# Conditioned transformer block: attention, gated MLP, generated adapter, layer norm

A Trainium2 kernel in raw Bass, and a series of changes to it. Each change is traced through the code, then its result is given.

The activations stay in SBUF as x, [128, 2, 4096], and pass through the phases prologue, layer0, attention, swiglu and adapter_and_norm before they are stored to out. Each phase gives every engine its own program. Most of these programs run through `pipeline`, in which one step handles several tiles at different lags, with the first and last steps unrolled and a loop between them. Many matrix products are built from high and low parts, accumulated in PSUM banks and evacuated by ScalarE or VectorE, while GpSimdE does elementwise work in SBUF. Within a phase, semaphores order the engines: a producer adds to a count as an instruction completes, and a consumer waits for a count, mostly computed from the tile index.

## The kernel

This version passes the check below. Parts that the changes do not touch are left out, as marked.

~~~python
from contextlib import ExitStack
import concourse.bass as bass
from concourse import mybir
FP32 = mybir.dt.float32
FP32R = mybir.dt.float32r
BF16 = mybir.dt.bfloat16
ALU = mybir.AluOpType
ACT = mybir.ActivationFunctionType
AX = mybir.AxisListType
P = 128
B, L, D, C = 64, 64, 256, 64
T = B * L
DH = D // P
FF = 1024
FC = FF // P
HEADS, HD = 16, 16
BN = 128
EPS = 1e-6
LN_EPS = 1e-5
ROUND = 1.5 * 2.0 ** 23
NORM, GAMMA1, BETA1, ALPHA1, GAMMA2, BETA2, ALPHA2, TAR = range(8)
NV = 8
# ... lines 23 to 29 left out
RING = 2
GEN_K = C + 2
GEN_N = BN * D // 2
GEN_W = 512
SPLITS = ((0, 0), (0, 1), (1, 0))
# ... lines 35 to 37 left out
    def live(self, lag):
        return not isinstance(self.t, int) or 0 <= self.t - lag < self.n
# ... lines 40 to 43 left out
    def at(self, lag):
        return self.t - lag if lag else self.t
    def turn(self, lag, ring):
        return (self.t - lag - self.slot(lag, ring)) // ring + 1
    def slot(self, lag, ring):
        return (self.k - lag) % ring
def pipeline(eng, n, lags, unroll, body):
    first = max(unroll, lags + 1)
    turns = (n - first) // unroll
    for t in range(first):
        body(Step(t, t % unroll, n))
    with eng.Fori(0, turns) as i:
        for k in range(first, first + unroll):
            body(Step(i * unroll + k, k % unroll, n))
    for t in range(first + turns * unroll, n + lags):
        body(Step(t, t % unroll, n))
def wait(eng, sem, count):
    if not isinstance(count, int) or count > 0:
        eng.wait_ge(sem, count)
def hold(eng, passed):
    eng.sem_inc(passed, 1)
def program(nc, io, out, stop=9):
    with ExitStack() as ctx:
        def sb(name, shape, dt=FP32, c=ctx):
            return c.enter_context(nc.sbuf_tensor(name, shape, dt))
        bank = [ctx.enter_context(nc.psum_tensor(f"bank{i}", [P, 512], FP32)) for i in range(8)]
# ... lines 70 to 83 left out
        core["mlp_sems"] = {n: ctx.enter_context(nc.semaphore("m_" + n)) for n in "xn_done h_done h_hi_done h_ready".split()}
        core["att_in"] = core["mlp_in"][:].rearrange("p h t -> p (h t)")[:, 0:DH * GT1].rearrange("p (h t) -> p h t", h=DH)
        core["att_parts"] = [[parts[0][:].rearrange("p h (b c l) -> p h b c l", c=2, l=L)] for parts in core["mlp_parts"]]
        core["att_sems"] = {n: ctx.enter_context(nc.semaphore("att_" + n)) for n in
# ... lines 88 to 96 left out
        adapter_w = nc.dram_tensor("adapter_w", [P, 2 * GEN_N], FP32, kind="Internal").ap()
        core["x_slot"] = sb("x_slot", [P, DH, GT3])
        core["x_slot_done"] = ctx.enter_context(nc.semaphore("x_slot_done"))
        slots = [sb("wd_slots", [P, RING, DH, GB3, BN]),
                 sb("wu_slots", [P, RING, DH, GB3, BN])]
        slot_loaded = [[ctx.enter_context(nc.semaphore(f"{w}_loaded{i}")) for i in range(RING)] for w in ("wd", "wu")]
# ... lines 103 to 107 left out
V_OUTB, V_BD, V_BU, V_LNW, V_LNB, V_LINB, V_EVEN, V_ODD = 0, 2, 3, 5, 7, 9, 11, 12
V_WW, V_ZERO = 13, 15
def prologue(nc, io, core, bank, up, downq):
    NCH = 8
    CH = T // NCH
    UP = 2 * FF // 4
    x, cond, vecs, wscale = core["x"], core["cond"], core["vecs"], core["wscale"]
    with ExitStack() as c:
        def sb(name, shape, dt=FP32):
            return c.enter_context(nc.sbuf_tensor(name, shape, dt))
        def sem(name):
            return c.enter_context(nc.semaphore(name))
# ... lines 120 to 135 left out
        def _(sp):
            sp.dma_start(cond_t[:], io["cond_t"]).then_inc(loaded_small, 16)
            sp.dma_start(cond_w[:], io["cond_w"]).then_inc(loaded_small, 16)
            sp.dma_start(vecs[:, 0:13], io["vecs"]).then_inc(loaded_small, 16)
            sp.dma_start(core["ident"][:], io["ident"]).then_inc(loaded_small, 16)
            for i in range(NCH):
                sp.dma_start(x[:, :, i * CH:(i + 1) * CH], io["x_t"][:, :, i * CH:(i + 1) * CH]).then_inc(loaded_x[i], 16)
                if i < 4:
                    sp.dma_start(up_f[:, :, i * UP:(i + 1) * UP], io["up_t"][:, :, i * UP:(i + 1) * UP]).then_inc(loaded_up[i], 16)
                if i == 4:
                    sp.dma_start(down_f[:], io["down_t"]).then_inc(loaded_down, 16)
        @block.gpsimd
        def _(pool):
            nc.gpsimd.memset(core["ones"][:], 1.0).then_inc(pool_done, 1)
            for i in range(NCH):
                pool.wait_ge(squares, i + 1)
                if i >= 2:
                    pool.wait_ge(squares_used, i - 1)
                nc.gpsimd.tensor_tensor(sq_sum[:, i % 2, :], sq[:, i % 2, 0, :], sq[:, i % 2, 1, :], ALU.add).then_inc(squares_summed, 1)
        @block.tensor
        def _(pe):
            pe.wait_ge(loaded_small, 64)
            for v in range(NV):
                for h in range(DH):
                    at = ((v % 4) * DH + h) * B
                    last = nc.tensor.matmul(bank[v // 4][:, at:at + B], cond_w[:, v * D + h * P:v * D + (h + 1) * P],
                                            cond_t[:], start=True, stop=True)
            last.then_inc(cond_ready, 1)
            pe.wait_ge(pool_done, 1)
            for i in range(NCH):
                pe.wait_ge(squares_summed, i + 1)
                for s in range(CH // P):
                    t = i * (CH // P) + s
                    last = nc.tensor.matmul(bank[2][:, t:t + 1], sq_sum[:, i % 2, s * P:(s + 1) * P],
                                            core["ones"][:, 0:1], start=True, stop=True)
                last.then_inc(squares_used, 1)
                if i == 5:
                    pe.wait_ge(down_sum, 1)
                    nc.tensor.matmul(bank[3][:, 0:1], core["ones"][:], wscale[:, 0:1], start=True, stop=True).then_inc(down_total, 1)
        @block.scalar
        def _(act):
            for i in range(NCH):
                act.wait_ge(loaded_x[i], 16)
                if i >= 2:
                    act.wait_ge(squares_summed, i - 1)
                nc.scalar.activation(sq[:, i % 2, :, :], x[:, :, i * CH:(i + 1) * CH], ACT.Square).then_inc(squares, 1)
                if i < 4:
                    act.wait_ge(loaded_up[i], 16)
# ... lines 184 to 198 left out
        def _(ve):
# ... lines 200 to 220 left out
            ve.wait_ge(dve, n[0])
            nc.vector.tensor_reduce(wscale[:, 0:1], down_f[:], AX.X, ALU.add, apply_absolute_value=True).then_inc(down_sum, 1)
            ve.wait_ge(down_total, 1)
            chained(nc.vector.tensor_scalar(wscale[:, 1:2], bank[3][:, 0:1], 1.0 / (D * FF), 1e-5, ALU.mult, ALU.max))
# ... lines 225 to 231 left out
def attention_rstd(nc, act, core, t):
    S = core["att_sems"]
# ... lines 234 to 238 left out
def attention_input(nc, pool, core, t, k, part):
    x, cond, stat, h, S = core["x"], core["cond"], core["stat"], core["att_in"], core["att_sems"]
    hi, lo = (parts[k] for parts in core["att_parts"])
    hb = h[:].rearrange("p h (b l) -> p h b l", b=GB1)
    def of_batches(v):
        return cond[:, v, :, bass.ds(t * GB1, GB1)].unsqueeze(3).to_broadcast([P, DH, GB1, L])
    if part == 0:
        pool.wait_ge(S["rstd_done"], t + 1)
        wait(pool, S["h_ready"], t)
        nc.gpsimd.tensor_tensor(h[:], x[:, :, bass.ds(t * GT1, GT1)], stat[:, bass.ds(t * GT1, GT1)].unsqueeze(1).to_broadcast([P, DH, GT1]),
                                ALU.mult).then_inc(S["xn_done"], 1)
    elif part == 1:
        pool.wait_ge(S["xn_done"], 2 * t + 1)
        nc.gpsimd.tensor_tensor(hb, hb, of_batches(GAMMA1), ALU.mult).then_inc(S["xn_done"], 1)
        pool.wait_ge(S["xn_done"], 2 * t + 2)
        nc.gpsimd.tensor_tensor(hb, hb, of_batches(BETA1), ALU.add).then_inc(S["h_done"], 1)
    else:
        pool.wait_ge(S["h_hi_done"], t + 1)
        nc.gpsimd.tensor_tensor(doubled(lo), h[:].rearrange("p h (b l) -> p (h b) l", l=L).unsqueeze(2).to_broadcast([P, DH * GB1, 2, L]),
                                doubled(hi).bitcast(FP32), ALU.subtract).then_inc(S["h_ready"], 1)
def attention_input_high(nc, act, core, t, k):
    S = core["att_sems"]
# ... lines 261 to 263 left out
def layer0(nc, io, core, bank, up, downq):
    N = T // P
    BT = P // L
    x, cond, stat, wscale = core["x"], core["cond"], core["stat"], core["wscale"]
    WCH = W1 // N
    with ExitStack() as c:
        def sb(name, shape, dt=FP32):
            return c.enter_context(nc.sbuf_tensor(name, shape, dt))
        def sem(name):
            return c.enter_context(nc.semaphore(name))
# ... lines 274 to 297 left out
        def _(sp):
            def body(s):
                wait(sp, w1_lo_done, s.at(3))
                sp.dma_start(stage[:, s.slot(0, 4), :], io["w1_t"][:, bass.ds(s.at(0) * WCH, WCH)]).then_inc(
                    stage_loaded[s.slot(0, 4)], 16)
            pipeline(sp, N, 0, 4, body)
# ... lines 304 to 318 left out
            def body(s):
                if s.live(0):
                    split_tile(s)
                if s.live(2):
                    part = bass.ds(s.at(2) * WCH, WCH)
                    pool.wait_ge(w1_hi_done, s.at(2) + 1)
                    nc.gpsimd.tensor_tensor(core["w1"][1][:, part], stage[:, s.slot(2, 4), :],
                                            core["w1"][0][:, part].bitcast(FP32), ALU.subtract).then_inc(w1_lo_done, 1)
                if s.live(3):
                    k = s.slot(3, 2)
                    pool.wait_ge(sq_done, s.at(3) + 1)
                    wait(pool, ss_ready, s.at(4))
                    nc.gpsimd.tensor_tensor(sq_sum[:, k], sq[:, k, 0], sq[:, k, 1], ALU.add).then_inc(sq_sum_done, 1)
                if s.last(1):
                    attention_input(nc, pool, core, 0, 0, 0)
                    attention_input(nc, pool, core, 0, 0, 1)
                if s.last(2):
                    attention_input(nc, pool, core, 0, 0, 2)
# ... lines 337 to 423 left out
        def _(ve):
            def body(s):
# ... lines 426 to 434 left out
                if s.live(0):
                    t, k = s.at(0), s.slot(0, 2)
                    wait(ve, round_done, s.at(1))
                    for j in range(2):
                        ve.wait_ge(gelu_done, 2 * t + j + 1)
                        nc.vector.scalar_tensor_tensor(out=h[:, k, j * 512:(j + 1) * 512], in0=bank[2 * j][:, :],
                                                       scalar=core["rstd0"][:, bass.ds(t, 1)], in1=gelu[:, j, :],
                                                       op0=ALU.mult, op1=ALU.mult).then_inc(h_done, 1)
                    m = small[:, s.slot(0, 4), :]
                    ve.wait_ge(h_done, 2 * t + 2)
                    wait(ve, y_done, s.at(3))
                    nc.vector.tensor_reduce(m[:, 0:1], h[:, k], AX.X, ALU.max, apply_absolute_value=True).then_inc(small_step, 1)
                    ve.wait_ge(small_step, 4 * t + 1)
                    nc.vector.tensor_scalar(m[:, 1:2], m[:, 0:1], 1e-5, 1.0 / 127.0, ALU.max, ALU.mult).then_inc(small_step, 1)
                    ve.wait_ge(small_step, 4 * t + 2)
                    nc.vector.reciprocal(m[:, 2:3], m[:, 1:2]).then_inc(small_step, 1)
                    nc.vector.tensor_scalar(m[:, 3:4], m[:, 0:1], 1e-5, wscale[:, 0:1], ALU.max, ALU.mult).then_inc(small_step, 1)
                if s.live(4):
                    ve.wait_ge(ss_ready, s.at(4) + 1)
                    nc.vector.tensor_copy(stat[:, bass.ds(s.at(4) * P, P)], ss_ps).then_inc(ss_done, 1)
            pipeline(ve, N, 4, 4, body)
def store(nc, core, bank, out, stop):
    with ExitStack() as c:
        def sem(name):
            return c.enter_context(nc.semaphore(name))
# ... lines 460 to 462 left out
        def _(sp):
            sp.dma_start(out, core["x"][:]).then_inc(stored, 16)
            sp.wait_ge(stored, 16)
def mlp_input(nc, pool, core, t, k):
    x, cond, stat, h, S = core["x"], core["cond"], core["stat"], core["mlp_in"], core["mlp_sems"]
    hi, lo = (parts[k] for parts in core["mlp_parts"])
    hb = h[:].rearrange("p h (b l) -> p h b l", b=GB3)
    def of_batches(v):
        return cond[:, v, :, bass.ds(t * GB3, GB3)].unsqueeze(3).to_broadcast([P, DH, GB3, L])
    wait(pool, S["h_ready"], t)
    nc.gpsimd.tensor_tensor(h[:], x[:, :, bass.ds(t * GT3, GT3)], stat[:, bass.ds(t * GT3, GT3)].unsqueeze(1).to_broadcast([P, DH, GT3]),
                            ALU.mult).then_inc(S["xn_done"], 1)
    pool.wait_ge(S["xn_done"], 2 * t + 1)
    nc.gpsimd.tensor_tensor(hb, hb, of_batches(GAMMA2), ALU.mult).then_inc(S["xn_done"], 1)
    pool.wait_ge(S["xn_done"], 2 * t + 2)
    nc.gpsimd.tensor_tensor(hb, hb, of_batches(BETA2), ALU.add).then_inc(S["h_done"], 1)
    pool.wait_ge(S["h_hi_done"], t + 1)
    nc.gpsimd.tensor_tensor(lo[:], h[:], hi[:].bitcast(FP32), ALU.subtract).then_inc(S["h_ready"], 1)
def mlp_input_high(nc, act, core, t, k):
    S = core["mlp_sems"]
    act.wait_ge(S["h_done"], t + 1)
    nc.scalar.activation(core["mlp_parts"][0][k][:], core["mlp_in"][:], ACT.Copy).then_inc(S["h_hi_done"], 1)
def attention(nc, io, core, bank):
    GT = 256
    GB = GT // L
    N = T // GT
    UNITS = 4
    SCALE = (HEADS / D) ** 0.5
    x, cond, stat, vecs, wscale = core["x"], core["cond"], core["stat"], core["vecs"], core["wscale"]
    w1 = core["w1"]
    with ExitStack() as c:
        def sb(name, shape, dt=FP32):
            return c.enter_context(nc.sbuf_tensor(name, shape, dt))
        def sem(name):
            return c.enter_context(nc.semaphore(name))
# ... lines 498 to 500 left out
        qs = sb("q_sb", [P, 2, 2, GT])
        ks = sb("k_sb", [P, 2, 2, GB, 2, L])
        vs = sb("v_sb", [P, 2, GB, D])
        vmask = sb("vmask", [P, 2 * D])
        p = sb("p_sb", [P, UNITS, 512])
        pt = sb("pt_sb", [P, 2, UNITS, 4, P])
        mx, rsum, rec = sb("mx", [P, 2, 8]), sb("rsum", [P, 2, 8]), sb("rec", [P, 2, 8])
        ot = [sb("ot_hi", [P, 2, GT], FP32R), sb("ot_lo", [P, 2, GT], FP32R)]
        ya = sb("y_alpha", [P, DH, GT])
        sq = sb("sq1", [P, DH, GT])
        o_ps = bank[7][:, :].rearrange("p (c t) -> p c t", c=2)
        names = ("q_ready q_done k_ready k_done v_ready v_done "
                 "s_ready max_done sub_done exp_done sum_done rec_done norm_done pt_ready pt_done pv_ready ot_hi_done "
                 "ot_done o_ready ya_done x_done sq_done ss_ready ss_ln_done ss_done mask_loaded").split()
        S = {n: sem("a_" + n) for n in names} | core["att_sems"]
        block = c.enter_context(nc.Block())
        def unit(s, r, back):
            lag = 2 if r >= back else 3
            j = (r - back) % UNITS
            return s.live(lag), s.at(lag) * UNITS + j, j
        def batches(ap):
            return ap.rearrange("p h (b l) -> p h b l", b=GB)
        def of_batches(v, s, lag):
            return cond[:, v, :, bass.ds(s.at(lag) * GB, GB)].unsqueeze(3).to_broadcast([P, DH, GB, L])
        @block.sync
        def _(sp):
            sp.dma_start(vmask[:], io["vmask"]).then_inc(S["mask_loaded"], 16)
        @block.gpsimd
        def _(pool):
            def normalise(s, r):
                live, u, j = unit(s, r, 1)
                if live:
                    pool.wait_ge(S["rec_done"], u + 1)
                    pu = p[:, j, :].rearrange("p (a k) -> p a k", a=8)
                    nc.gpsimd.tensor_tensor(pu, pu, rec[:, j % 2, :].unsqueeze(2).to_broadcast([P, 8, L]),
                                            ALU.mult).then_inc(S["norm_done"], 1)
            def body(s):
                normalise(s, 0)
                make = s.live(0) and not s.first()
                if make:
                    attention_input(nc, pool, core, s.at(0), s.slot(0, 2), 0)
                normalise(s, 1)
                if make:
                    attention_input(nc, pool, core, s.at(0), s.slot(0, 2), 1)
                normalise(s, 2)
                normalise(s, 3)
                if make:
                    wait(pool, S["v_ready"], 2 * s.at(1) if s.live(2) else 0)
                    attention_input(nc, pool, core, s.at(0), s.slot(0, 2), 2)
            pipeline(pool, N, 5, 2, body)
            pool.wait_ge(S["x_done"], 2)
            pool.wait_ge(S["ss_ln_done"], 2)
            pool.wait_ge(S["h_ready"], N)
            mlp_input(nc, pool, core, 0, 0)
        @block.tensor
        def _(pe):
            def project(s, w, ps, out_ready):
                k = s.slot(1, 2)
                for m in range(2):
                    for n, (a, b) in enumerate(SPLITS):
                        for d in range(DH):
                            last = nc.tensor.matmul(ps[:, m * GT:(m + 1) * GT],
                                                    w1[a][:, w + d * D + m * P:w + d * D + (m + 1) * P], h[b][k][:, d, :, 0, :],
                                                    start=n == d == 0, stop=n == 2 and d == DH - 1)
                last.then_inc(S[out_ready], 1)
            def queries(s):
                if s.live(1):
                    pe.wait_ge(S["h_ready"], s.at(1) + 1)
                    wait(pe, S["v_done"], 2 * s.at(2) + 1 if s.live(2) else 0)
                    project(s, W1_Q, bank[5], "q_ready")
# ... lines 571 to 574 left out
            def values(s, half):
                if not s.live(2):
                    return
                k = s.slot(2, 2)
                pe.wait_ge(S["q_done" if half == 0 else "k_done"], s.at(2) + 1)
                for m in range(2):
                    for n, (a, b) in enumerate(SPLITS):
                        for d in range(DH):
                            last = nc.tensor.matmul(bank[5 + half][:, m * D:(m + 1) * D], h[a][k][:, d, 2 * half + m, :, :],
                                                    w1[b][:, W1_V + d * D:W1_V + (d + 1) * D],
                                                    start=n == d == 0, stop=n == 2 and d == DH - 1)
                last.then_inc(S["v_ready"], 1)
            def scores(s, r):
                if not s.live(2):
                    return
                k, u = s.slot(2, 2), s.at(2) * UNITS + r
                if r == 0:
                    pe.wait_ge(S["k_done"], s.at(2) + 1)
                    pe.wait_ge(S["q_done"], s.at(2) + 1)
                wait(pe, S["sub_done"], u - 1)
                rows = slice(32 * r, 32 * r + 32)
                for pair in range(2):
                    for m in range(2):
                        at = (pair * 2 + m) * P
                        for member in range(2):
                            b = pair * 2 + member
                            last = nc.tensor.matmul(bank[r % 2][L * member:L * (member + 1), at:at + P],
                                                    qs[rows, k, m, b * L:(b + 1) * L],
                                                    ks[rows, k, m, b, :, :], start=True, stop=True)
                last.then_inc(S["s_ready"], 1)
            def transposes(s, r):
                live, u, j = unit(s, r, 3)
                if not live:
                    return
                pe.wait_ge(S["norm_done"], u + 1)
                wait(pe, S["pt_done"], u - 1)
                for n in range(4):
                    last = nc.tensor.transpose(bank[2 + j % 2][:, n * P:(n + 1) * P], p[:, j, n * P:(n + 1) * P], core["ident"][:])
                last.then_inc(S["pt_ready"], 1)
            def weighted_values(s):
# ... lines 615 to 618 left out
                pe.wait_ge(S["v_done"], 2 * s.at(3) + 2)
                wait(pe, S["ot_done"], s.at(3))
                for pair in range(2):
                    for m in range(2):
                        for member in range(2):
                            b = pair * 2 + member
                            for j in range(UNITS):
                                head = (m * 4 + j) * 32
                                last = nc.tensor.matmul(o_ps[32 * j:32 * j + 32, m, b * L:(b + 1) * L],
                                                        vs[:, k, b, head:head + 32],
                                                        pt[:, k, j, pair * 2 + m, member * L:(member + 1) * L],
                                                        start=True, stop=True)
                last.then_inc(S["pv_ready"], 1)
            def squares(s):
                if s.live(5):
                    pe.wait_ge(S["sq_done"], s.at(5) + 1)
                    pe.wait_ge(S["ya_done"], s.at(5) + 1)
                    for d in range(DH):
                        last = nc.tensor.matmul(bank[4][:, 0:GT], core["ones"][:], sq[:, d, :], start=d == 0, stop=d == DH - 1)
                    last.then_inc(S["ss_ready"], 1)
            def output(s):
                if s.live(4):
                    pe.wait_ge(S["ot_done"], s.at(4) + 1)
                    wait(pe, S["ss_done"], s.at(5) + 1 if s.live(5) else 0)
                    for m in range(DH):
                        for n, (a, b) in enumerate(SPLITS):
                            for d in range(2):
                                last = nc.tensor.matmul(bank[4][:, m * GT:(m + 1) * GT],
                                                        w1[a][:, W1_O + d * D + m * P:W1_O + d * D + (m + 1) * P], ot[b][:, d, :],
                                                        start=n == d == 0, stop=n == 2 and d == 1)
                    last.then_inc(S["o_ready"], 1)
            def body(s):
                squares(s)
                values(s, 0)
                scores(s, 0)
                transposes(s, 0)
                values(s, 1)
                output(s)
                scores(s, 1)
                transposes(s, 1)
                queries(s)
                scores(s, 2)
                transposes(s, 2)
                keys(s)
                scores(s, 3)
                weighted_values(s)
                transposes(s, 3)
            pe.wait_ge(S["mask_loaded"], 16)
            pipeline(pe, N, 5, 2, body)
        @block.scalar
        def _(act):
# ... lines 670 to 684 left out
            def body(s):
                k1 = s.slot(1, 2)
                if s.live(4):
                    act.wait_ge(S["pv_ready"], s.at(4) + 1)
                    wait(act, S["o_ready"], s.at(4))
                    nc.scalar.activation(ot[0][:], o_ps, ACT.Copy).then_inc(S["ot_hi_done"], 1)
                if s.live(0) and not s.first():
                    attention_rstd(nc, act, core, s.at(0))
                if s.live(5):
                    st = stat[:, bass.ds(s.at(5) * GT, GT)]
                    act.wait_ge(S["ss_ready"], s.at(5) + 1)
                    hold(act, S["passed"])
                    nc.scalar.activation(st, bank[4][:, 0:GT], ACT.Ln, scale=1.0 / D, bias=wscale[:, 3:4]).then_inc(S["ss_done"], 1)
                    act.wait_ge(S["ss_done"], s.at(5) + 1)
                    hold(act, S["passed"])
                    nc.scalar.activation(st, st, ACT.Exp, scale=-0.5).then_inc(S["ss_ln_done"], 1)
                exponentials(s, 0)
                take_transposed(s, 0)
# ... lines 703 to 713 left out
                        ins = nc.scalar.activation(ks[:, k1].rearrange("p c b e k -> p (c b) e k")[:, :, parity, :],
                                                   bank[6][:, :].rearrange("p (a k) -> p a k", k=L), ACT.Copy,
                                                   scale=vecs[:, V_EVEN + parity:V_EVEN + parity + 1])
                    ins.then_inc(S["k_done"], 1)
                if s.last(4):
                    act.wait_ge(S["v_ready"], 2 * N)
                    mlp_input_high(nc, act, core, 0, 0)
                if s.live(4):
                    act.wait_ge(S["x_done"], s.at(4) + 1)
                    wait(act, S["ss_ready"], s.at(4))
                    hold(act, S["passed"])
                    nc.scalar.activation(sq[:], x[:, :, bass.ds(s.at(4) * GT, GT)], ACT.Square).then_inc(S["sq_done"], 1)
                exponentials(s, 3)
                take_transposed(s, 3)
                if s.live(0) and not s.first():
                    wait(act, S["v_ready"], 2 * s.at(1) if s.live(2) else 0)
                    attention_input_high(nc, act, core, s.at(0), s.slot(0, 2))
            pipeline(act, N, 5, 2, body)
        @block.vector
        def _(ve):
            def softmax(s, r):
# ... lines 735 to 746 left out
                if live:
                    ve.wait_ge(S["exp_done"], u + 1)
                    wait(ve, S["rec_done"], u - 1)
                    nc.vector.tensor_reduce(rsum[:, j % 2, :], p[:, j, :].rearrange("p (a k) -> p a k", a=8), AX.X,
                                            ALU.add).then_inc(S["sum_done"], 1)
                    ve.wait_ge(S["sum_done"], u + 1)
                    wait(ve, S["norm_done"], u - 1)
                    nc.vector.reciprocal(rec[:, j % 2, :], rsum[:, j % 2, :]).then_inc(S["rec_done"], 1)
            def take_values(s, half):
                if s.live(2):
                    ve.wait_ge(S["v_ready"], 2 * s.at(2) + half + 1)
                    wait(ve, S["pv_ready"], s.at(3) if s.live(4) else 0)
                    nc.vector.tensor_tensor(vs[:, s.slot(2, 2), 2 * half:2 * half + 2, :],
                                            bank[5 + half][:, :].rearrange("p (b f) -> p b f", b=2),
                                            vmask[:].rearrange("p (b f) -> p b f", b=2), ALU.mult).then_inc(S["v_done"], 1)
            def body(s):
                if s.live(4):
                    ve.wait_ge(S["ot_hi_done"], s.at(4) + 1)
                    wait(ve, S["o_ready"], s.at(4))
                    nc.vector.tensor_tensor(ot[1][:], o_ps, ot[0][:].bitcast(FP32), ALU.subtract).then_inc(S["ot_done"], 1)
                softmax(s, 0)
                take_values(s, 0)
                softmax(s, 1)
                take_values(s, 1)
                softmax(s, 2)
                if s.live(4):
                    t = s.at(4)
                    ve.wait_ge(S["o_ready"], t + 1)
                    wait(ve, S["x_done"], t)
                    nc.vector.tensor_tensor(batches(ya[:]), batches(bank[4][:, :].rearrange("p (h t) -> p h t", h=DH)),
                                            of_batches(ALPHA1, s, 4), ALU.mult).then_inc(S["ya_done"], 1)
                    ve.wait_ge(S["ya_done"], t + 1)
                    xt = x[:, :, bass.ds(t * GT, GT)]
                    nc.vector.tensor_tensor(xt, xt, ya[:], ALU.add).then_inc(S["x_done"], 1)
                softmax(s, 3)
            ve.wait_ge(S["mask_loaded"], 16)
            pipeline(ve, N, 5, 2, body)
def swiglu(nc, io, core, bank, adapter_w, slots, slot_loaded):
    GT = 512
    GB = GT // L
    N = T // GT
    x, cond, stat, vecs, w1 = core["x"], core["cond"], core["stat"], core["vecs"], core["w1"]
    with ExitStack() as c:
        def sb(name, shape, dt=FP32):
            return c.enter_context(nc.sbuf_tensor(name, shape, dt))
        def sem(name):
            return c.enter_context(nc.semaphore(name))
# ... lines 794 to 805 left out
        S = {n: sem("m_" + n) for n in names} | core["mlp_sems"]
# ... lines 807 to 811 left out
            def body(s):
                for f in range(FC):
                    if s.live(0):
                        e = s.at(0) * FC + f
                        wait(sp, S["gen_done"], e - 1)
                        sp.dma_start(hyper[:, f % 2, :], io["gen_t"][:, bass.ds(e * 2 * GEN_W, 2 * GEN_W)]).then_inc(
                            hyper_loaded[f % 2], 16)
                    lag, k = (0, f - 1) if f else (1, FC - 1)
                    if s.live(lag):
                        e = s.at(lag) * FC + k
                        sp.wait_ge(S["gen_copied"], e + 1)
                        sp.dma_start(adapter_w[:, bass.ds(e * GEN_W, GEN_W)], made[:, k % 2, :]).then_inc(made_stored[k % 2], 16)
# ... lines 824 to 832 left out
        def _(pool):
            def body(s):
                if s.live(0) and not s.first():
                    wait(pool, S["hidden_ready"], FC * s.at(1) if s.live(2) else 0)
                    mlp_input(nc, pool, core, s.at(0), s.slot(0, 2))
            pipeline(pool, N, 2, 2, body)
# ... lines 839 to 878 left out
            def body(s):
                for f in range(FC):
                    hidden_chunk(s, f)
                    generate(s, f)
                    out_chunk(s, (f - 1) % FC, 1 if f else 2)
            pipeline(pe, N, 2, 2, body)
        @block.scalar
        def _(act):
            def body(s):
                for f in range(FC):
                    if s.live(1):
                        u = s.at(1) * FC + f
                        act.wait_ge(S["gate_ready"], u + 1)
                        wait(act, S["g_done"], u - 1 if s.live(2) or f >= 2 else 0)
                        nc.scalar.activation(silu[:, f % 2, :], bank[2 * (f % 2)][:, :], ACT.Silu).then_inc(S["silu_done"], 1)
                        act.wait_ge(S["g_done"], u + 1)
                        wait(act, S["g_used"], u - 1 if s.live(2) or f >= 2 else 0)
                        nc.scalar.activation(gs[0][:, f % 2, :], g[:, f % 2, :], ACT.Copy).then_inc(S["g_hi_done"], 1)
                    if s.live(1):
                        e = s.at(1) * FC + f
                        act.wait_ge(S["gen_done"], e + 1)
                        wait(act, made_stored[f % 2], 16 * (s.at(1) * (FC // 2) + f // 2))
                        nc.scalar.activation(made[:, f % 2, :], bank[6 + f % 2][:, :], ACT.Copy).then_inc(S["gen_copied"], 1)
                    if f == 3 and s.live(0) and not s.first():
                        wait(act, S["hidden_ready"], FC * s.at(1) if s.live(2) else 0)
                        mlp_input_high(nc, act, core, s.at(0), s.slot(0, 2))
            pipeline(act, N, 2, 2, body)
            act.wait_ge(S["x_done"], 1)
            nc.scalar.activation(core["x_slot"][:], x[:, :, 0:GT], ACT.Copy).then_inc(core["x_slot_done"], 1)
        @block.vector
        def _(ve):
            ve.wait_ge(S["cond_loaded"], 16)
            nc.vector.tensor_scalar(gen_factors[:], gen_cond[:, 0:B], gen_cond[:, B:B + 1], None, ALU.mult).then_inc(S["factors_ready"], 1)
            def body(s):
                for f in range(FC):
                    if f == 1 and s.live(2):
                        t = s.at(2)
                        ve.wait_ge(S["g_used"], FC * t + FC)
                        wait(ve, S["x_done"], t)
                        for m in range(DH):
                            nc.vector.scalar_tensor_tensor(out=ya[:, m, :].rearrange("p (b l) -> p b l", b=GB),
                                                           in0=bank[4 + m][:, :].rearrange("p (b l) -> p b l", b=GB),
                                                           scalar=vecs[:, V_OUTB + m:V_OUTB + m + 1],
                                                           in1=cond[:, ALPHA2, m, bass.ds(t * GB, GB)].unsqueeze(2).to_broadcast([P, GB, L]),
                                                           op0=ALU.add, op1=ALU.mult).then_inc(S["ya_done"], 1)
                    if s.live(1):
                        u = s.at(1) * FC + f
# ... lines 926 to 928 left out
                        nc.vector.tensor_tensor(g[:, f % 2, :], bank[2 * (f % 2) + 1][:, :], silu[:, f % 2, :],
                                                ALU.mult).then_inc(S["g_done"], 1)
                        ve.wait_ge(S["g_hi_done"], u + 1)
                        nc.vector.tensor_tensor(gs[1][:, f % 2, :], g[:, f % 2, :], gs[0][:, f % 2, :].bitcast(FP32),
                                                ALU.subtract).then_inc(S["g_ready"], 1)
                    if f == 3 and s.live(2):
                        t = s.at(2)
                        ve.wait_ge(S["ya_done"], 2 * t + 2)
                        xt = x[:, :, bass.ds(t * GT, GT)]
                        nc.vector.tensor_tensor(xt, xt, ya[:], ALU.add).then_inc(S["x_done"], 1)
            pipeline(ve, N, 2, 2, body)
def load_adapter_w(sp, adapter_w, slots, slot_loaded, weight, t, k):
# ... lines 941 to 943 left out
def adapter_and_norm(nc, core, bank, adapter_w, slots, slot_loaded, out):
    N = T // GT3
    x, vecs, cond, wscale = core["x"], core["vecs"], core["cond"], core["wscale"]
    with ExitStack() as c:
        def sb(name, shape, dt=FP32):
            return c.enter_context(nc.sbuf_tensor(name, shape, dt))
# ... lines 950 to 958 left out
        S = {n: c.enter_context(nc.semaphore("a_" + n)) for n in names} | {"xg_done": core["x_slot_done"]}
# ... lines 960 to 963 left out
        def _(sp):
            def body(s):
                if s.live(RING):
                    sp.wait_ge(S["down_ready"], s.at(RING) + 1)
                    load_adapter_w(sp, adapter_w, slots, slot_loaded, 0, s.at(0), s.slot(0, RING))
                    sp.wait_ge(S["up_ready"], s.at(RING) + 1)
                    load_adapter_w(sp, adapter_w, slots, slot_loaded, 1, s.at(0), s.slot(0, RING))
            pipeline(sp, N, 0, RING, body)
        @block.scalar
        def _(act):
            nc.scalar.preload_act_table_set("natural_log_exp_and_others")
            def body(s):
                if s.live(0) and not s.first():
                    wait(act, S["down_ready"], s.at(0))
                    hold(act, S["passed"])
                    nc.scalar.activation(xg[:], x[:, :, bass.ds(s.at(0) * GT3, GT3)], ACT.Copy).then_inc(S["xg_done"], 1)
                if s.live(2):
                    t = s.at(2)
                    act.wait_ge(S["xc_done"], DH * (t + 1))
                    wait(act, S["sq_sum_done"], t)
                    nc.scalar.activation(sq[:], xc[:, s.slot(2, 2)], ACT.Square).then_inc(S["sq_done"], 1)
                if s.live(2):
                    t, k = s.at(2), s.slot(2, 2)
                    act.wait_ge(S["var_ready"], t + 1)
                    wait(act, S["norm_done"], t - 1)
                    nc.scalar.activation(rstd[:, k, :], var_ps[:, :], ACT.Ln, scale=1.0 / D, bias=wscale[:, 2:3]).then_inc(S["ln_done"], 1)
                    act.wait_ge(S["ln_done"], t + 1)
                    nc.scalar.activation(rstd[:, k, :], rstd[:, k, :], ACT.Exp, scale=-0.5).then_inc(S["rstd_done"], 1)
                if s.live(3):
                    act.wait_ge(S["out_done"], DH * (s.at(3) + 1))
                    act.dma_start(out[:, :, bass.ds(s.at(3) * GT3, GT3)], x[:, :, bass.ds(s.at(3) * GT3, GT3)]).then_inc(S["stored"], 16)
            act.wait_ge(S["prep"], 6)
            pipeline(act, N, 3, RING, body)
            act.wait_ge(S["stored"], 16 * N)
        @block.tensor
        def _(pe):
            def body(s):
                if s.live(1):
                    t, k = s.at(1), s.slot(1, RING)
                    pe.wait_ge(wu_loaded[k], 16 * DH * s.turn(1, RING))
                    pe.wait_ge(S["inner_done"], t + 1)
                    wait(pe, S["x_done"], DH * t)
                    for m in range(DH):
                        for b in range(GB3):
# ... lines 1008 to 1024 left out
                if s.live(2):
                    t = s.at(2)
                    pe.wait_ge(S["sq_sum_done"], t + 1)
                    wait(pe, S["ln_done"], t)
                    nc.tensor.matmul(var_ps[:, :], core["ones"][:], sq_sum[:], start=True, stop=True).then_inc(S["var_ready"], 1)
                if s.live(1):
                    t = s.at(1)
                    pe.wait_ge(S["x_sum_done"], t + 1)
                    wait(pe, S["xc_done"], DH * t)
                    nc.tensor.matmul(mean_ps[:, :], core["ones"][:], x_sum[:], start=True, stop=True).then_inc(S["mean_ready"], 1)
            pipeline(pe, N, 2, RING, body)
        @block.gpsimd
        def _(pool):
            def body(s):
                if s.live(3):
                    t, k = s.at(3), s.slot(3, 2)
                    pool.wait_ge(S["rstd_done"], t + 1)
                    nc.gpsimd.tensor_tensor(xc[:, k], xc[:, k], rstd[:, k, :].unsqueeze(1).to_broadcast([P, DH, GT3]),
                                            ALU.mult).then_inc(S["norm_done"], 1)
                if s.live(2):
                    t = s.at(2)
                    pool.wait_ge(S["sq_done"], t + 1)
                    wait(pool, S["var_ready"], t)
                    nc.gpsimd.tensor_tensor(sq_sum[:], sq[:, 0, :], sq[:, 1, :], ALU.add).then_inc(S["sq_sum_done"], 1)
                if s.live(1):
                    t = s.at(1)
                    pool.wait_ge(S["x_done"], DH * (t + 1))
                    wait(pool, S["mean_ready"], t)
                    nc.gpsimd.tensor_tensor(x_sum[:], x[:, 0, bass.ds(t * GT3, GT3)], x[:, 1, bass.ds(t * GT3, GT3)],
                                            ALU.add).then_inc(S["x_sum_done"], 1)
            pipeline(pool, N, 3, RING, body)
        @block.vector
        def _(ve):
            def body(s):
                if s.live(1):
                    t = s.at(1)
                    for m in range(DH):
                        xt = x[:, m, bass.ds(t * GT3, GT3)]
                        ve.wait_ge(S["up_ready"], t + 1)
                        nc.vector.scalar_tensor_tensor(out=xt, in0=up_ps[m][:, :], scalar=vecs[:, V_BU + m:V_BU + m + 1],
                                                       in1=xt, op0=ALU.add, op1=ALU.add).then_inc(S["x_done"], 1)
                if s.live(3):
                    t, k = s.at(3), s.slot(3, 2)
                    ve.wait_ge(S["norm_done"], t + 1)
                    for m in range(DH):
                        nc.vector.scalar_tensor_tensor(out=x[:, m, bass.ds(t * GT3, GT3)].rearrange("p (b l) -> p b l", b=GB3),
                                                       in0=xc[:, k, m, :].rearrange("p (b l) -> p b l", b=GB3),
                                                       scalar=gain[:, m:m + 1],
                                                       in1=shift[:, m, bass.ds(t * GB3, GB3)].unsqueeze(2).to_broadcast([P, GB3, L]),
                                                       op0=ALU.mult, op1=ALU.add).then_inc(S["out_done"], 1)
                if s.live(0):
                    t = s.at(0)
                    ve.wait_ge(S["down_ready"], t + 1)
                    wait(ve, S["up_ready"], t)
                    nc.vector.tensor_scalar(inner[:], down_ps[:, :], vecs[:, V_BD:V_BD + 1], 0.0, ALU.add,
                                            ALU.max).then_inc(S["inner_done"], 1)
                if s.live(1):
                    t, k = s.at(1), s.slot(1, 2)
                    ve.wait_ge(S["mean_ready"], t + 1)
                    wait(ve, S["out_done"], DH * (t - 1))
                    for m in range(DH):
                        nc.vector.scalar_tensor_tensor(out=xc[:, k, m, :], in0=mean_ps[:, :], scalar=-1.0 / D,
                                                       in1=x[:, m, bass.ds(t * GT3, GT3)], op0=ALU.mult,
                                                       op1=ALU.add).then_inc(S["xc_done"], 1)
            nc.vector.memset(wscale[:, 2:3], LN_EPS).then_inc(S["prep"], 1)
            nc.vector.tensor_tensor(gain[:], vecs[:, V_LNW:V_LNW + DH], vecs[:, V_LNW:V_LNW + DH], ALU.mult).then_inc(S["prep"], 1)
            for m in range(DH):
                lnb, lnw = (vecs[:, v + m:v + m + 1] for v in (V_LNB, V_LNW))
                nc.vector.tensor_scalar(shift[:, m, :], cond[:, TAR, m, :], lnb, lnw, ALU.add, ALU.mult).then_inc(S["prep"], 1)
                ve.wait_ge(S["prep"], 3 + 2 * m)
                nc.vector.tensor_scalar(shift[:, m, :], shift[:, m, :], lnb, None, ALU.add).then_inc(S["prep"], 1)
            ve.wait_ge(S["prep"], 6)
            pipeline(ve, N, 3, RING, body)
def layouts(a):
# ... lines 1099 to 1109 left out
    io = {
# ... lines 1111 to 1118 left out
        "vmask": np.tile(((np.arange(D) // HD) % 2)[None, :] == (np.arange(P) // L)[:, None], (1, 2)).astype(np.float32),
# ... lines 1120 to 1137 left out
def kernel(**inputs):
# ... lines 1139 to 1142 left out
    io = {k: nc.dram_tensor("in_" + k, v.shape, mybir.dt.from_np(v.dtype), kind="ExternalInput").ap() for k, v in arrays.items()}
    out = nc.dram_tensor("out", [P, DH, T], FP32, kind="ExternalOutput").ap()
# ... lines 1145 to 1149 left out
~~~

## The check

Each version is built for the chip and then run in the instruction-level simulator with its race detector on. The run must end, and the outputs must be finite and agree with the reference within bounds. A version can fail by a data race (a PSUM bank conflict among them), a semaphore race, a deadlock, NaN or inf, wrong values, a read of memory that it has not written, or a refusal by the build. The simulator fills memory that was never written with NaN and refuses most reads of bytes that still belong to an earlier tile.

## Change 1, to the kernel above

~~~diff
--- before.py
+++ after.py
@@ -169,7 +169,7 @@
                     last = nc.tensor.matmul(bank[2][:, t:t + 1], sq_sum[:, i % 2, s * P:(s + 1) * P],
                                             core["ones"][:, 0:1], start=True, stop=True)
                 last.then_inc(squares_used, 1)
-                if i == 5:
+                if i == 4:
                     pe.wait_ge(down_sum, 1)
                     nc.tensor.matmul(bank[3][:, 0:1], core["ones"][:], wscale[:, 0:1], start=True, stop=True).then_inc(down_total, 1)
         @block.scalar
@@ -1065,8 +1065,8 @@
                                                        in1=xt, op0=ALU.add, op1=ALU.add).then_inc(S["x_done"], 1)
                 if s.live(3):
                     t, k = s.at(3), s.slot(3, 2)
-                    ve.wait_ge(S["norm_done"], t + 1)
                     for m in range(DH):
+                        ve.wait_ge(S["norm_done"], DH * t + m + 1)
                         nc.vector.scalar_tensor_tensor(out=x[:, m, bass.ds(t * GT3, GT3)].rearrange("p (b l) -> p b l", b=GB3),
                                                        in0=xc[:, k, m, :].rearrange("p (b l) -> p b l", b=GB3),
                                                        scalar=gain[:, m:m + 1],
~~~

The edit moves the matmul that raises down_total from prologue chunk 5 to chunk 4, and makes VectorE wait on norm_done once per half, for DH * t + m + 1. Two things are to be checked: whether GpSimdE's increments of norm_done reach every count that VectorE waits for, and whether down_sum can arrive while TensorE waits for it after chunk 4.

GpSimdE multiplies `xc[:, k]`, both halves, in one instruction with one increment of `norm_done`, so the count after tile t is t + 1. VectorE asks for 2t + 1 and then 2t + 2. Tile 0's second half needs 2, which tile 1's multiplication supplies. In step 4 VectorE is at tile 1 and needs 3, then 4.

In step 4 ScalarE issues tile 2's `Square` and `Exp`, bringing `sq_done` and `rstd_done` to 3, and then waits in its `s.live(3)` block for `out_done` at 2 * (1 + 1) = 4. GpSimdE's step 5 multiplies tile 2: `norm_done` is 3, and VectorE's first half brings `out_done` to 3. VectorE's second half needs `norm_done` 4, tile 3's multiplication in GpSimdE's step 6. GpSimdE stands in step 5, waiting for `sq_done` 4. That is ScalarE's `Square` of step 5, behind its wait for `out_done` 4. The circle is closed.

In the prologue, the wait after chunk 4 holds back the sixth `squares_used`, which in the printed code only GpSimdE's sum at i = 7 awaits. That place is no obstacle.

Verdict: it deadlocks.

Result: the version deadlocked.

~~~text
DeadlockException: Deadlock detected!
simulate(): machine quiescent with 5 timeline(s) still parked — deadlock:
  Core 0: ACT waits for DVE, DVE waits for PL, PL waits for ACT.
  The program has branches, so an instruction said to be still to come may never run.
  Core 0: ACT is stuck at I-8647 (FusedRegOps, just before kernel.py:994): a_out_done (Sem224) is 3 and must be >= 4. DVE I-8332 (TensorScalarPtr, kernel.py:1070) adds 1 on each pass of its loop, and DVE is stuck in that loop at I-8662; 9 more instructions would add to it.
  Core 0: DVE is stuck at I-8662 (FusedRegOps, just before kernel.py:1070): a_norm_done (Sem223) is 3 and must be >= 4. PL I-8178 (TensorTensor, kernel.py:1042) adds 1 on each pass of its loop, and PL is stuck in that loop at I-8206; 4 more instructions would add to it.
[cut]
~~~

## Change 2, to the kernel above

~~~diff
--- before.py
+++ after.py
@@ -1039,8 +1039,8 @@
                 if s.live(3):
                     t, k = s.at(3), s.slot(3, 2)
                     pool.wait_ge(S["rstd_done"], t + 1)
-                    nc.gpsimd.tensor_tensor(xc[:, k], xc[:, k], rstd[:, k, :].unsqueeze(1).to_broadcast([P, DH, GT3]),
-                                            ALU.mult).then_inc(S["norm_done"], 1)
+                    for m in range(DH):
+                        nc.gpsimd.tensor_tensor(xc[:, k, m, :], xc[:, k, m, :], rstd[:, k, :], ALU.mult).then_inc(S["norm_done"], 1)
                 if s.live(2):
                     t = s.at(2)
                     pool.wait_ge(S["sq_done"], t + 1)
~~~

The edit splits GpSimdE's multiplication of xc[:, k] by rstd into DH instructions, one per half, each of which increments norm_done. Two things are to be checked: whether VectorE's wait for norm_done at t + 1 covers both halves of xc[:, k] that it then reads, and whether ScalarE's wait at t - 1 covers every earlier read of the rstd slot that it overwrites.

GpSimdE now adds 1 to `norm_done` after each half, so half m of tile t is increment 2t + m + 1. VectorE still waits once, for t + 1, and then reads `xc[:, k, m, :]` for both m. At tile 0 it waits for 1. That covers GpSimdE's write of half 0; the write of half 1 is increment 2. VectorE's other wait in that step ahead of these reads, `up_ready`, comes from a TensorE product issued before TensorE waits for anything of GpSimdE's step 3. VectorE's read of half 1 of slot 0 is therefore unordered against GpSimdE's in-place multiplication of the same elements, and it can take values not yet scaled by rstd. This is a race at the first tile.

ScalarE's wait at t - 1 is 1 for tile 2, while tile 0's two reads of that rstd slot are increments 1 and 2. The second read is ordered another way: `var_ready` 3 follows `sq_sum_done` 3, from an add that GpSimdE issues after both. The Trainium skill's "GPSIMD Engine Reference" has each core finish its share of one instruction before the next, so this place holds.

Verdict: it fails with a data race.

Result: the version failed with a data race.

~~~text
RaceCondition: Single-core race (core 0)
READ(centred) without proper synchronization with prior op WRITE(centred) which is Pool instruction #339, but this READ is only synchronized with Pool instructions through #338.
Prior Instruction I-8162 :  PL TensorTensor out=[dt.float32@centred_set+512:[[2048, 128], [1, 512]]] in=[dt.float32@centred_set+512:[[2048, 128], [1, 512]], dt.float32@rstd3_set:[[1024, 128], [1, 512]]] op=AluOpType.mult  update:S[a_norm_done]++1
[cut]
~~~

## Change 3, to the kernel above

~~~diff
--- before.py
+++ after.py
@@ -169,7 +169,7 @@
                     last = nc.tensor.matmul(bank[2][:, t:t + 1], sq_sum[:, i % 2, s * P:(s + 1) * P],
                                             core["ones"][:, 0:1], start=True, stop=True)
                 last.then_inc(squares_used, 1)
-                if i == 5:
+                if i == 4:
                     pe.wait_ge(down_sum, 1)
                     nc.tensor.matmul(bank[3][:, 0:1], core["ones"][:], wscale[:, 0:1], start=True, stop=True).then_inc(down_total, 1)
         @block.scalar
@@ -985,7 +985,7 @@
                 if s.live(2):
                     t, k = s.at(2), s.slot(2, 2)
                     act.wait_ge(S["var_ready"], t + 1)
-                    wait(act, S["norm_done"], t - 1)
+                    wait(act, S["norm_done"], DH * (t - 1))
                     nc.scalar.activation(rstd[:, k, :], var_ps[:, :], ACT.Ln, scale=1.0 / D, bias=wscale[:, 2:3]).then_inc(S["ln_done"], 1)
                     act.wait_ge(S["ln_done"], t + 1)
                     nc.scalar.activation(rstd[:, k, :], rstd[:, k, :], ACT.Exp, scale=-0.5).then_inc(S["rstd_done"], 1)
@@ -1039,8 +1039,8 @@
                 if s.live(3):
                     t, k = s.at(3), s.slot(3, 2)
                     pool.wait_ge(S["rstd_done"], t + 1)
-                    nc.gpsimd.tensor_tensor(xc[:, k], xc[:, k], rstd[:, k, :].unsqueeze(1).to_broadcast([P, DH, GT3]),
-                                            ALU.mult).then_inc(S["norm_done"], 1)
+                    for m in range(DH):
+                        nc.gpsimd.tensor_tensor(xc[:, k, m, :], xc[:, k, m, :], rstd[:, k, :], ALU.mult).then_inc(S["norm_done"], 1)
                 if s.live(2):
                     t = s.at(2)
                     pool.wait_ge(S["sq_done"], t + 1)
@@ -1065,8 +1065,8 @@
                                                        in1=xt, op0=ALU.add, op1=ALU.add).then_inc(S["x_done"], 1)
                 if s.live(3):
                     t, k = s.at(3), s.slot(3, 2)
-                    ve.wait_ge(S["norm_done"], t + 1)
                     for m in range(DH):
+                        ve.wait_ge(S["norm_done"], DH * t + m + 1)
                         nc.vector.scalar_tensor_tensor(out=x[:, m, bass.ds(t * GT3, GT3)].rearrange("p (b l) -> p b l", b=GB3),
                                                        in0=xc[:, k, m, :].rearrange("p (b l) -> p b l", b=GB3),
                                                        scalar=gain[:, m:m + 1],
~~~

The edit splits GpSimdE's normalising multiplication into DH instructions, rewrites both waits on norm_done in units of DH, and moves the down_total matmul to prologue chunk 4. Two things are to be checked: whether the new norm_done counts cover each half of xc and both reads of the reused rstd slot, and whether down_sum can arrive while TensorE waits for it after chunk 4.

GpSimdE issues two multiplications per tile, so half m of tile t is increment 2t + m + 1 of `norm_done`. VectorE waits for `DH * t + m + 1`, the same number, directly before it reads that half. Eight tiles give 16 increments, and the last wait is 2 * 7 + 1 + 1 = 16.

ScalarE's `Ln` of tile t overwrites the rstd slot of tile t - 2, whose two reads are increments 2t - 3 and 2t - 2; `DH * (t - 1)` is 2t - 2. For tiles 0 and 1 it is -2 and 0, which `wait` skips, and the slots are fresh. Tile t - 2 is multiplied in GpSimdE's step t + 1 from an `Exp` of ScalarE's step t, while this `Ln` belongs to step t + 2, so the count arrives.

After chunk 4 TensorE has raised `squares_used` five times. The sixth, now behind `down_sum`, is awaited in the printed code only by GpSimdE's sum at i = 7. The reduction reads `down_f`, whose transfer the sync engine issues at `i == 4` with no wait ahead of it, and nothing printed ties it to the sixth increment, so `down_sum` arrives.

Verdict: it passes the check.

Result: the version passed the check.

## Change 4, to the kernel above

~~~diff
--- before.py
+++ after.py
@@ -985,7 +985,7 @@
                 if s.live(2):
                     t, k = s.at(2), s.slot(2, 2)
                     act.wait_ge(S["var_ready"], t + 1)
-                    wait(act, S["norm_done"], t - 1)
+                    wait(act, S["norm_done"], DH * (t - 1))
                     nc.scalar.activation(rstd[:, k, :], var_ps[:, :], ACT.Ln, scale=1.0 / D, bias=wscale[:, 2:3]).then_inc(S["ln_done"], 1)
                     act.wait_ge(S["ln_done"], t + 1)
                     nc.scalar.activation(rstd[:, k, :], rstd[:, k, :], ACT.Exp, scale=-0.5).then_inc(S["rstd_done"], 1)
@@ -1065,8 +1065,8 @@
                                                        in1=xt, op0=ALU.add, op1=ALU.add).then_inc(S["x_done"], 1)
                 if s.live(3):
                     t, k = s.at(3), s.slot(3, 2)
-                    ve.wait_ge(S["norm_done"], t + 1)
                     for m in range(DH):
+                        ve.wait_ge(S["norm_done"], DH * t + m + 1)
                         nc.vector.scalar_tensor_tensor(out=x[:, m, bass.ds(t * GT3, GT3)].rearrange("p (b l) -> p b l", b=GB3),
                                                        in0=xc[:, k, m, :].rearrange("p (b l) -> p b l", b=GB3),
                                                        scalar=gain[:, m:m + 1],
~~~

The edit rewrites ScalarE's wait on norm_done as DH * (t - 1) and VectorE's as DH * t + m + 1 per half, with GpSimdE's multiplication unchanged. Two things are to be checked: whether GpSimdE's increments of norm_done reach VectorE's count for every t and m, and whether ScalarE's count can be reached before the Ln that overwrites rstd[:, k, :].

GpSimdE multiplies a whole tile in one instruction, so `norm_done` is t + 1 after tile t and 8 in all. VectorE asks for 2t + 1 and 2t + 2. In step 4 it is at tile 1 and needs 3, then 4. GpSimdE's tile 2 gives 3, and VectorE's first half raises `out_done` to 3. The count 4 is tile 3's multiplication, in GpSimdE's step 6. Before it, GpSimdE's step 5 waits for `sq_done` 4, tile 3's `Square` in ScalarE's step 5. ScalarE is still in step 4, at the store's wait for `out_done` 2 * (1 + 1) = 4, which needs VectorE's second half. VectorE waits for GpSimdE, GpSimdE for ScalarE, and ScalarE for VectorE.

ScalarE's new count is 2 at tile 2, and tile 1's multiplication reaches it, so that `Ln` runs in step 4. At tile 3 the count is 4. That is tile 3's own multiplication, which needs the `Exp` behind this very `Ln`. This second fault belongs to ScalarE's step 5, and ScalarE never leaves the store of step 4, so the first circle is met first.

Verdict: it deadlocks.

Result: the version deadlocked.

~~~text
DeadlockException: Deadlock detected!
simulate(): machine quiescent with 5 timeline(s) still parked — deadlock:
  Core 0: DVE waits for PL, PL waits for ACT, ACT waits for DVE.
  The program has branches, so an instruction said to be still to come may never run.
  Core 0: DVE is stuck at I-8665 (FusedRegOps, just before kernel.py:1070): a_norm_done (Sem223) is 3 and must be >= 4. PL I-8180 (TensorTensor, kernel.py:1042) adds 1 on each pass of its loop, and PL is stuck in that loop at I-8208; 4 more instructions would add to it.
  Core 0: PL is stuck at I-8208 (EventSemaphore, just before kernel.py:1048): a_sq_done (Sem218) is 3 and must be >= 4. ACT I-7590 (Activation, kernel.py:984) adds 1 on each pass of its loop, and ACT is stuck in that loop at I-8650; 3 more instructions would add to it.
[cut]
~~~

## Change 5, to the kernel above

~~~diff
--- before.py
+++ after.py
@@ -507,11 +507,11 @@
         mx, rsum, rec = sb("mx", [P, 2, 8]), sb("rsum", [P, 2, 8]), sb("rec", [P, 2, 8])
         ot = [sb("ot_hi", [P, 2, GT], FP32R), sb("ot_lo", [P, 2, GT], FP32R)]
         ya = sb("y_alpha", [P, DH, GT])
-        sq = sb("sq1", [P, DH, GT])
+        sq, sq_sum = sb("sq1", [P, DH, GT]), sb("sq1_sum", [P, GT])
         o_ps = bank[7][:, :].rearrange("p (c t) -> p c t", c=2)
         names = ("q_ready q_done k_ready k_done v_ready v_done "
                  "s_ready max_done sub_done exp_done sum_done rec_done norm_done pt_ready pt_done pv_ready ot_hi_done "
-                 "ot_done o_ready ya_done x_done sq_done ss_ready ss_ln_done ss_done mask_loaded").split()
+                 "ot_done o_ready ya_done x_done sq_done sq_sum_done ss_ready ss_ln_done ss_done mask_loaded").split()
         S = {n: sem("a_" + n) for n in names} | core["att_sems"]
         block = c.enter_context(nc.Block())
         def unit(s, r, back):
@@ -544,14 +544,19 @@
                     attention_input(nc, pool, core, s.at(0), s.slot(0, 2), 1)
                 normalise(s, 2)
                 normalise(s, 3)
+                if s.live(4):
+                    pool.wait_ge(S["sq_done"], s.at(4) + 1)
+                    wait(pool, S["ss_ready"], s.at(4))
+                    nc.gpsimd.tensor_tensor(sq_sum[:], sq[:, 0], sq[:, 1], ALU.add).then_inc(S["sq_sum_done"], 1)
                 if make:
                     wait(pool, S["v_ready"], 2 * s.at(1) if s.live(2) else 0)
                     attention_input(nc, pool, core, s.at(0), s.slot(0, 2), 2)
+                if s.last(3):
+                    pool.wait_ge(S["x_done"], 2)
+                    pool.wait_ge(S["ss_ln_done"], 2)
+                    pool.wait_ge(S["h_ready"], N)
+                    mlp_input(nc, pool, core, 0, 0)
             pipeline(pool, N, 5, 2, body)
-            pool.wait_ge(S["x_done"], 2)
-            pool.wait_ge(S["ss_ln_done"], 2)
-            pool.wait_ge(S["h_ready"], N)
-            mlp_input(nc, pool, core, 0, 0)
         @block.tensor
         def _(pe):
             def project(s, w, ps, out_ready):
@@ -631,11 +636,9 @@
                 last.then_inc(S["pv_ready"], 1)
             def squares(s):
                 if s.live(5):
-                    pe.wait_ge(S["sq_done"], s.at(5) + 1)
+                    pe.wait_ge(S["sq_sum_done"], s.at(5) + 1)
                     pe.wait_ge(S["ya_done"], s.at(5) + 1)
-                    for d in range(DH):
-                        last = nc.tensor.matmul(bank[4][:, 0:GT], core["ones"][:], sq[:, d, :], start=d == 0, stop=d == DH - 1)
-                    last.then_inc(S["ss_ready"], 1)
+                    nc.tensor.matmul(bank[4][:, 0:GT], core["ones"][:], sq_sum[:], start=True, stop=True).then_inc(S["ss_ready"], 1)
             def output(s):
                 if s.live(4):
                     pe.wait_ge(S["ot_done"], s.at(4) + 1)
@@ -648,10 +651,10 @@
                                                         start=n == d == 0, stop=n == 2 and d == 1)
                     last.then_inc(S["o_ready"], 1)
             def body(s):
-                squares(s)
                 values(s, 0)
                 scores(s, 0)
                 transposes(s, 0)
+                squares(s)
                 values(s, 1)
                 output(s)
                 scores(s, 1)
@@ -720,7 +723,7 @@
                     mlp_input_high(nc, act, core, 0, 0)
                 if s.live(4):
                     act.wait_ge(S["x_done"], s.at(4) + 1)
-                    wait(act, S["ss_ready"], s.at(4))
+                    wait(act, S["sq_sum_done"], s.at(4))
                     hold(act, S["passed"])
                     nc.scalar.activation(sq[:], x[:, :, bass.ds(s.at(4) * GT, GT)], ACT.Square).then_inc(S["sq_done"], 1)
                 exponentials(s, 3)
~~~

The edit has GpSimdE add the halves of sq into sq_sum for a single squares matmul, issues squares after transposes(s, 0), and moves mlp_input into the step s.last(3). Two things are to be checked: whether mlp_input can finish there without needing anything GpSimdE issues later, and whether the ss_ready that ScalarE awaits depends on nothing ScalarE issues after that wait.

With N = 16, `s.last(3)` is step 18, and the sum of tile 14 is issued there ahead of `mlp_input`. The waits for `x_done` 2, `ss_ln_done` 2 and `h_ready` 16 are met by earlier steps. Inside, `h_hi_done` comes from `mlp_input_high` in ScalarE's step 19. ScalarE's printed waits ahead of that call include `pv_ready` 16, `ss_ready` 15 and `v_ready` 32. `pv_ready` 16 needs unit 3 of tile 15, normalised by `normalise(s, 0)` of step 18; `ss_ready` 15 needs the sum of tile 14. Both precede `mlp_input`. GpSimdE's only later instruction in this phase is tile 15's sum, for `ss_ready` 16.

In step s ScalarE awaits `ss_ready` for tile s - 5, whose `Square`, `ya` and sum belong to step s - 1. `squares(s)` now follows `transposes(s, 0)`: `unit(s, 0, 3)` is unit 1 of tile s - 3, normalised by `normalise(s - 1, 2)`, ahead of that same sum. `scores(s, 0)` needs `k_done` of tile s - 2, which ScalarE raises at lag 1, in step s - 1. The `sub_done` and `pt_done` counts there reach back to unit 2 of tile s - 3, normalised by `normalise(s - 1, 3)`, and to unit 3 of tile s - 4, which the `pv_ready` wait at the head of ScalarE's step s already needs. As far as the printed code shows, the new position asks for nothing later than step s - 1.

Verdict: it passes the check.

Result: the version passed the check.

## Change 6, on top of change 5

~~~diff
--- before.py
+++ after.py
@@ -651,6 +651,7 @@
                                                         start=n == d == 0, stop=n == 2 and d == 1)
                     last.then_inc(S["o_ready"], 1)
             def body(s):
+                squares(s)
                 values(s, 0)
                 scores(s, 0)
                 transposes(s, 0)
~~~

The edit adds a call of squares(s) at the head of TensorE's body in attention and keeps the call after transposes(s, 0). Two things are to be checked: whether the increments of ss_ready per tile match the counts that ScalarE and GpSimdE wait for, and whether every write of bank[4][:, 0:GT] by squares is ordered against ScalarE's Ln read of it.

Each call of `squares` ends in one increment of `ss_ready`, and `body` now calls it twice, so each tile adds 2. ScalarE waits for `s.at(5) + 1`: at tile 0 that is 1, met by the call at the head. At tile 1 it is 2, which tile 0 alone has supplied, so that `Ln` is no longer tied to its own sum. GpSimdE's rewrite of `sq_sum` for tile 1 stays ordered all the same, because it needs `sq_done` 2, hence `x_done` 2 and `o_ready` 2, and `output(s)` follows both calls on TensorE.

In step 5 the head call writes `bank[4][:, 0:GT]`, and ScalarE starts tile 0's `Ln` from it on `ss_ready` 1. The second call writes the same columns. Its waits, `sq_sum_done` 1 and `ya_done` 1, are already met. TensorE's only printed wait for `ss_done` stands in `output(s)`, after that call. The write and the `Ln` read share bank 4 with nothing between them, which the Trainium skill's "PSUM — Partial Sum Buffer" calls a collision. It is met at tile 0, before the short count of tile 1.

Verdict: it fails with a data race.

Result: the version failed with a data race.

~~~text
PsumBankConflict: PSUM bank conflict (core 0): PE WRITE(bank4) and the earlier Activation READ(bank4) both use PSUM bank 4, partitions 0-31, and nothing orders them: the earlier instruction is Activation instruction #294 and engine PE is only synchronized with Activation instructions through #287. Two engines may not access one 2048-byte PSUM bank within the same 32-partition quadrant at the same time, reads included and whether or not their bytes overlap (here partitions 0-127 on Activation and 0-127 on PE): the bank is one single-ported RAM per partition and the hardware does not arbitrate. On trn2 the NEFF runs to completion and NRT reports TRAINIUM_NC_ERROR_TYPE_PSUM_COLLISION (NRT_EXEC_COMPLETED_WITH_ERR, code 1004), a colliding read can return corrupted data and a colliding Activation or DVE write is mostly dropped; measured for every pairing of a PE write, an Activation read or write and a DVE read or write in one block, clean across quadrants and across banks. Order the two with a semaphore wait, or put them on different banks. (neuron-cc's scheduler fences such pairs, in a pass concourse does not run; Tile serializes the accesses to each PSUM bank.)
[cut]
~~~

## Change 7, on top of change 3

~~~diff
--- before.py
+++ after.py
@@ -169,7 +169,7 @@
                     last = nc.tensor.matmul(bank[2][:, t:t + 1], sq_sum[:, i % 2, s * P:(s + 1) * P],
                                             core["ones"][:, 0:1], start=True, stop=True)
                 last.then_inc(squares_used, 1)
-                if i == 4:
+                if i == 5:
                     pe.wait_ge(down_sum, 1)
                     nc.tensor.matmul(bank[3][:, 0:1], core["ones"][:], wscale[:, 0:1], start=True, stop=True).then_inc(down_total, 1)
         @block.scalar
@@ -990,11 +990,12 @@
                     act.wait_ge(S["ln_done"], t + 1)
                     nc.scalar.activation(rstd[:, k, :], rstd[:, k, :], ACT.Exp, scale=-0.5).then_inc(S["rstd_done"], 1)
                 if s.live(3):
-                    act.wait_ge(S["out_done"], DH * (s.at(3) + 1))
-                    act.dma_start(out[:, :, bass.ds(s.at(3) * GT3, GT3)], x[:, :, bass.ds(s.at(3) * GT3, GT3)]).then_inc(S["stored"], 16)
+                    for m in range(DH):
+                        act.wait_ge(S["out_done"], DH * s.at(3) + m + 1)
+                        act.dma_start(out[:, m, bass.ds(s.at(3) * GT3, GT3)], x[:, m, bass.ds(s.at(3) * GT3, GT3)]).then_inc(S["stored"], 16)
             act.wait_ge(S["prep"], 6)
             pipeline(act, N, 3, RING, body)
-            act.wait_ge(S["stored"], 16 * N)
+            act.wait_ge(S["stored"], 16 * DH * N)
         @block.tensor
         def _(pe):
             def body(s):
~~~

The edit returns the down_total matmul to prologue chunk 5 and splits each output store into DH transfers, each behind its own out_done count, with the final stored count scaled. Two things are to be checked: whether out_done at DH * s.at(3) + m + 1 means half m of that tile of x is final, and whether 16 * DH * N equals the sum of all increments of stored.

VectorE's output loop writes `x[:, m, ...]` of tile t with one increment of `out_done` per half, m = 0 first, so half m of tile t is increment 2t + m + 1. ScalarE waits for `DH * s.at(3) + m + 1`, the same number, and the transfer that follows reads only `x[:, m, ...]` of that tile. VectorE's other write of the tile, the add that raises `x_done`, belongs to lag 1, two steps earlier, and nothing in this phase writes the tile afterwards. The write behind the count is the final one. VectorE's counts for tile s - 3 need GpSimdE's multiplication in step s, from an `Exp` of ScalarE's step s - 1, so ScalarE never waits on its own later work.

Each transfer adds 16 to `stored`. Two halves over N = 8 tiles make 16 transfers and 256 in all, and `16 * DH * N` is 256. The Trainium skill's "DMA: Bandwidth & Descriptors" says that only the full increment means the data has landed. With several transfers sharing `stored`, ScalarE waits just for the total, which leaves none outstanding.

Verdict: it passes the check.

Result: the version passed the check.

## Change 8, on top of change 5

~~~diff
--- before.py
+++ after.py
@@ -551,12 +551,11 @@
                 if make:
                     wait(pool, S["v_ready"], 2 * s.at(1) if s.live(2) else 0)
                     attention_input(nc, pool, core, s.at(0), s.slot(0, 2), 2)
-                if s.last(3):
-                    pool.wait_ge(S["x_done"], 2)
-                    pool.wait_ge(S["ss_ln_done"], 2)
-                    pool.wait_ge(S["h_ready"], N)
-                    mlp_input(nc, pool, core, 0, 0)
             pipeline(pool, N, 5, 2, body)
+            pool.wait_ge(S["x_done"], 2)
+            pool.wait_ge(S["ss_ln_done"], 2)
+            pool.wait_ge(S["h_ready"], N)
+            mlp_input(nc, pool, core, 0, 0)
         @block.tensor
         def _(pe):
             def project(s, w, ps, out_ready):
~~~

The edit moves mlp_input and its three waits from GpSimdE's step s.last(3) in attention to after the pipeline call. Two things are to be checked: whether GpSimdE can reach the h_done that mlp_input_high awaits at s.last(4) without a sq_done that ScalarE issues later, and whether mlp_input writes mlp_in and mlp_parts only after the last reads of att_in and att_parts.

In attention N = 16, so `s.last(4)` is step 19, where lag 4 is at tile 15. In that step GpSimdE's body reaches `pool.wait_ge(S["sq_done"], s.at(4) + 1)`, which is 16; tiles 0 to 14 have given 15. ScalarE's body in step 19 has the `if s.last(4):` block ahead of the `Square` that raises `sq_done`. In that block `mlp_input_high` waits for the MLP's `h_done` at 1. Its only source is the third instruction of `mlp_input`, which GpSimdE now issues after `pipeline` returns, behind step 19. So GpSimdE waits for `sq_done` 16 from ScalarE, and ScalarE waits for `h_done` 1 from GpSimdE. Neither queue can pass its wait, and the run does not end.

The buffers are not at fault. `att_in` is last read for tile 15's part 2, and `h_ready` at 16 covers that read. `att_parts` is last read by `values` of tile 15, and ScalarE waits for `v_ready` 32 before `mlp_input_high`, while `mlp_input` writes `lo` only after `h_hi_done`. This place holds, but `mlp_input` is never reached.

Verdict: it deadlocks.

Result: the version deadlocked.

~~~text
DeadlockException: Deadlock detected!
simulate(): machine quiescent with 6 timeline(s) still parked — deadlock:
  Core 0: PL waits for ACT, ACT waits for PL.
  The program has branches, so an instruction said to be still to come may never run.
  Core 0: PL is stuck at I-2335 (EventSemaphore, just before kernel.py:550): a_sq_done (Sem183) is 15 and must be >= 16. ACT I-4163 (Activation, kernel.py:727) would add 1, but comes 2 instructions after I-4159, where ACT is stuck.
  Core 0: ACT is stuck at I-4159 (Activation, kernel.py:484): m_h_done (Sem101) is 0 and must be >= 1. PL I-2344 (TensorTensor, kernel.py:478) would add 1, but comes 5 instructions after I-2335, where PL is stuck; 5 more instructions would add to it.
[cut]
~~~

## Change 9, on top of change 7

~~~diff
--- before.py
+++ after.py
@@ -169,7 +169,7 @@
                     last = nc.tensor.matmul(bank[2][:, t:t + 1], sq_sum[:, i % 2, s * P:(s + 1) * P],
                                             core["ones"][:, 0:1], start=True, stop=True)
                 last.then_inc(squares_used, 1)
-                if i == 5:
+                if i == 4:
                     pe.wait_ge(down_sum, 1)
                     nc.tensor.matmul(bank[3][:, 0:1], core["ones"][:], wscale[:, 0:1], start=True, stop=True).then_inc(down_total, 1)
         @block.scalar
@@ -1066,8 +1066,8 @@
                                                        in1=xt, op0=ALU.add, op1=ALU.add).then_inc(S["x_done"], 1)
                 if s.live(3):
                     t, k = s.at(3), s.slot(3, 2)
+                    ve.wait_ge(S["norm_done"], t + 1)
                     for m in range(DH):
-                        ve.wait_ge(S["norm_done"], DH * t + m + 1)
                         nc.vector.scalar_tensor_tensor(out=x[:, m, bass.ds(t * GT3, GT3)].rearrange("p (b l) -> p b l", b=GB3),
                                                        in0=xc[:, k, m, :].rearrange("p (b l) -> p b l", b=GB3),
                                                        scalar=gain[:, m:m + 1],
~~~

The edit moves the down_total matmul to prologue chunk 4 and replaces VectorE's per-half waits on norm_done with one wait for t + 1 before the loop. Two things are to be checked: whether down_sum can arrive while TensorE waits for it after chunk 4, and whether norm_done at t + 1 means GpSimdE has finished both halves of xc[:, k] for tile t.

By the end of chunk 4 TensorE has raised `squares_used` five times. GpSimdE's `pool.wait_ge(squares_used, i - 1)` is met through i = 6; only i = 7 needs the sixth, now behind `down_sum`. Seven sums satisfy ScalarE's largest printed wait on `squares_summed`, 6. The reduction takes `down_f` from a transfer issued with no wait ahead of it, and nothing printed ties it to the sixth increment. `down_sum` arrives.

In the version it starts from, GpSimdE multiplies each half in its own instruction, so tile t's halves are increments 2t + 1 and 2t + 2 of `norm_done`. VectorE now waits once, for t + 1, and then reads both halves. At tile 0 the count is 1: the multiplication of `xc[:, 0, 0, :]` is complete, and that of `xc[:, 0, 1, :]`, increment 2, is not covered. VectorE has no wait between m = 0 and m = 1, so its read of half 1 runs unordered against GpSimdE's write of the same elements. For tile 1 the count is 2, both increments of tile 0 and none of tile 1. The race is met at tile 0, half 1.

Verdict: it fails with a data race.

Result: the version failed with a data race.

~~~text
RaceCondition: Single-core race (core 0)
READ(centred) without proper synchronization with prior op WRITE(centred) which is Pool instruction #339, but this READ is only synchronized with Pool instructions through #338.
Prior Instruction I-8196 :  PL TensorTensor out=[dt.float32@centred_set+512:[[2048, 128], [1, 512]]] in=[dt.float32@centred_set+512:[[2048, 128], [1, 512]], dt.float32@rstd3_set:[[1024, 128], [1, 512]]] op=AluOpType.mult  update:S[a_norm_done]++1
[cut]
~~~
